# A change to a kernel

A Trainium2 kernel in raw Bass. Each change is traced through the code before it is run; then its result is given, and at the end why.

## The inputs

From the reference program:

~~~python
kernel_name = 'mk_cond_resid_d2_seqx_r2_655991'
_drawn_inputs = setup_inputs
def setup_inputs(seed: int=0):
    np.random.seed(seed)
    _w = jnp.asarray
    def _rec_inputs():
        import jax
        import jax.numpy as jnp
        _rk = jax.random.key(seed)
        x = -0.0003929 + 0.9999 * jax.random.normal(jax.random.fold_in(_rk, 1), (64, 128, 512), jnp.float32)
        _lenS = 128 - jax.random.randint(jax.random.fold_in(_rk, 7), (64,), 0, max(1, 128 // 4) + 1, jnp.int32)
        _lenS2 = 128 - jax.random.randint(jax.random.fold_in(_rk, 8), (64,), 0, max(1, 128 // 4) + 1, jnp.int32)
        itok_B_0_2 = jax.random.randint(jax.random.fold_in(_rk, 11), (64,), 0, 3, jnp.int32)
        itok_B_0_63 = jax.random.randint(jax.random.fold_in(_rk, 12), (64,), 0, 64, jnp.int32)
        return (x, itok_B_0_2, itok_B_0_63)
    x, itok_B_0_2, itok_B_0_63 = _rec_inputs()
    def _L0_cond_setup():
        import jax, jax.numpy as jnp
        import numpy as np
        NEG_INF = -1e+30
        key = jax.random.key(seed)
        k1, k2, k3, k4, k5 = jax.random.split(key, 5)
        B, S, D, A = (16, 512, 512, 128)
        hidden = jax.random.normal(k1, (B, S, D), dtype=jnp.float32)
        W1 = jax.random.normal(k2, (D, A), dtype=jnp.float32) / np.sqrt(D)
        b1 = jax.random.normal(k3, (A,), dtype=jnp.float32) * 0.01
        v = jax.random.normal(k4, (A,), dtype=jnp.float32) / np.sqrt(A)
        prompt_type_ids = jax.random.randint(k5, (B,), 0, 3, dtype=jnp.int32)
        return {'hidden': hidden, 'W1': W1, 'b1': b1, 'v': v, 'prompt_type_ids': prompt_type_ids}
    _L0_cond_all = _L0_cond_setup()
    _L0_cond_in = {k: v for k, v in _L0_cond_all.items() if k in ('W1', 'b1', 'v')}
    del _L0_cond_all
    def _L1_cond_setup():
        import jax, jax.numpy as jnp
        import numpy as np
        NUM_CATEGORIES = 64
        INPUT_DIM = 512
        HIDDEN_DIM = 512
        B = 128
        S = 64
        key = jax.random.key(seed)
        kx, kc, kw = jax.random.split(key, 3)
        x = jax.random.normal(kx, (B, S, INPUT_DIM), dtype=jnp.float32)
        cat_ids = jax.random.randint(kc, (B,), 0, NUM_CATEGORIES, dtype=jnp.int32)
        W = 0.02 * jax.random.normal(kw, (NUM_CATEGORIES, INPUT_DIM, HIDDEN_DIM), dtype=jnp.float32)
        b = jnp.zeros((NUM_CATEGORIES, HIDDEN_DIM), dtype=jnp.float32)
        return {'x': x, 'cat_ids': cat_ids, 'W': W, 'b': b}
    _L1_cond_all = _L1_cond_setup()
    _L1_cond_in = {k: v for k, v in _L1_cond_all.items() if k in ('W', 'b')}
    del _L1_cond_all
    return {'x': x, 'itok_B_0_2': itok_B_0_2, 'itok_B_0_63': itok_B_0_63, 'L0_cond_W1': _L0_cond_in['W1'], 'L0_cond_b1': _L0_cond_in['b1'], 'L0_cond_v': _L0_cond_in['v'], 'L1_cond_W': _L1_cond_in['W'], 'L1_cond_b': _L1_cond_in['b']}
def setup_inputs(seed=0):
    import zlib
    import numpy as np
    out = dict(_drawn_inputs(seed))
    spreads = {'L1_cond_b': (0.0, 0.1)}
    factors = {'L0_cond_W1': 4.115, 'L0_cond_b1': 8.0, 'L0_cond_v': 3.449}
    for name, (base, spread) in spreads.items():
        noise = np.random.default_rng([zlib.crc32(name.encode()), seed]).standard_normal(out[name].shape)
        drawn = base * np.exp(spread * noise) if base else spread * noise
        out[name] = jnp.asarray(drawn.astype(out[name].dtype))
    for name, factor in factors.items():
        out[name] = (out[name] * factor).astype(out[name].dtype)
    return out
~~~

## The kernel

This version passes the check below.

~~~python
from contextlib import ExitStack
import concourse.bass as bass
from concourse import mybir
ALU = mybir.AluOpType
ACT = mybir.ActivationFunctionType
AXIS_X = mybir.AxisListType.X
F32 = mybir.dt.float32
F32R = mybir.dt.float32r
BF16 = mybir.dt.bfloat16
I32 = mybir.dt.int32
MASKED = -1e30
def program(nc, x, types, cats, w1, b1, v, w, bias, out):
    B, S, D = x.shape
    A = w1.shape[1]
    C = w.shape[0]
    P = 128
    assert S == P and A == P and D % P == 0
    DC = D // P
    HALF = DC // 2
    G = 4
    TURN = 2 * G
    GROUPS = B // G
    TURNS = B // TURN
    NX, NW, NZ, NO, NB = TURN, 4, 2, 4, TURN
    ctx = ExitStack()
    with ctx:
        def sb(name, shape, dt):
            return ctx.enter_context(nc.sbuf_tensor(name, shape, dt))
        def bank(name):
            return ctx.enter_context(nc.psum_tensor(name, [P, 512], F32))
        def sem(name):
            return ctx.enter_context(nc.semaphore(name))
        x_sb = [sb(f"x_sb{i}", [P, D], F32) for i in range(NX)]
        z_sb = [sb(f"z_sb{i}", [P, D], F32) for i in range(NZ)]
        z_hi = [sb(f"z_hi{i}", [P, D], F32R) for i in range(NZ)]
        z_lo = [sb(f"z_lo{i}", [P, D], F32R) for i in range(NZ)]
        out_sb = [sb(f"out_sb{i}", [P, D], F32) for i in range(NO)]
        xT_hi = [sb(f"xT_hi{i}", [P, DC, G * S], F32R) for i in range(2)]
        xT_lo = [sb(f"xT_lo{i}", [P, DC, G * S], F32R) for i in range(2)]
        w_raw = [sb(f"w_raw{i}", [P, DC, D], F32) for i in range(NW)]
        w_hi = [sb(f"w_hi{i}", [P, DC, D], F32R) for i in range(2)]
        w_lo = [sb(f"w_lo{i}", [P, DC, D], F32R) for i in range(2)]
        bias_rows = [sb(f"bias_rows{i}", [2, D], F32R) for i in range(NB)]
        attn = sb("attn", [P, G * S], F32)
        probs = sb("probs", [P, G, S], F32)
        mix = sb("mix", [P, G, S], F32)
        mix_hi = [sb(f"mix_hi{i}", [P, G, S], F32R) for i in range(2)]
        mix_lo = [sb(f"mix_lo{i}", [P, G, S], F32R) for i in range(2)]
        neg_max = sb("neg_max", [P, G], F32)
        row_sum = sb("row_sum", [P, G], F32)
        row_div = sb("row_div", [P, G], F32)
        row_scale = sb("row_scale", [P, G], F32)
        w1_raw = sb("w1_raw", [P, DC, A], F32)
        w1_hi = sb("w1_hi", [P, DC, A], F32R)
        w1_lo = sb("w1_lo", [P, DC, A], F32R)
        b1_col = sb("b1_col", [P, 1], F32)
        v_col = sb("v_col", [P, 1], F32)
        v_wide = sb("v_wide", [P, P], F32)
        ident = sb("ident", [P, P], F32)
        ident_bf = sb("ident_bf", [P, P], BF16)
        penalty = sb("penalty", [P, 3, S], BF16)
        ones = sb("ones", [2, P], F32R)
        b_raw = sb("b_raw", [C, D], F32)
        b_hi = sb("b_hi", [C, D], F32R)
        b_lo = sb("b_lo", [C, D], F32R)
        cat_row = sb("cat_row", [1, B], I32)
        type_all = sb("type_all", [P, B], I32)
        is_prefix = sb("is_prefix", [P, B], F32)
        is_postfix = sb("is_postfix", [P, B], F32)
        type_tmp = sb("type_tmp", [P, B], F32)
        type_row = sb("type_row", [1, B], I32)
        row_i = sb("row_i", [P, 2], I32)
        row_f = sb("row_f", [P, 2], F32)
        seen = sb("seen", [P, B], F32)
        b_split = nc.dram_tensor("b_split", (C, 2, D), F32, kind="Internal").ap()
        ps_xT = [bank("ps_xT0"), bank("ps_xT1")]
        ps_mix = bank("ps_mix")
        ps_scores = bank("ps_scores")
        ps_xw = [bank("ps_xw0"), bank("ps_xw1")]
        ps_pz = [bank("ps_pz0"), bank("ps_pz1")]
        small_in = [sem(f"small_in{i}") for i in range(6)]
        x_in = [sem(f"x_in{i}") for i in range(NX)]
        w_in = [sem(f"w_in{i}") for i in range(NW)]
        bias_in = [sem(f"bias_in{i}") for i in range(NB)]
        out_stored = [sem(f"out_stored{i}") for i in range(NO)]
        b_split_stored = sem("b_split_stored")
        pool_step = sem("pool_step")
        consts_ready = sem("consts_ready")
        setup_step = sem("setup_step")
        b_hi_ready = sem("b_hi_ready")
        b_parts_ready = sem("b_parts_ready")
        w1_hi_ready = sem("w1_hi_ready")
        pe_consts_ready = sem("pe_consts_ready")
        xT_done = sem("xT_done")
        xT_hi_ready = sem("xT_hi_ready")
        xT_lo_ready = sem("xT_lo_ready")
        w_hi_ready = sem("w_hi_ready")
        w_lo_ready = sem("w_lo_ready")
        pre_done = sem("pre_done")
        attn_ready = sem("attn_ready")
        scores_done = sem("scores_done")
        neg_max_ready = sem("neg_max_ready")
        exp_ready = sem("exp_ready")
        div_ready = sem("div_ready")
        scale_ready = sem("scale_ready")
        probs_ready = sem("probs_ready")
        probsT_done = sem("probsT_done")
        mix_ready = sem("mix_ready")
        mix_hi_ready = sem("mix_hi_ready")
        mix_lo_ready = sem("mix_lo_ready")
        xw_done = sem("xw_done")
        z_ready = sem("z_ready")
        z_hi_ready = sem("z_hi_ready")
        z_lo_ready = sem("z_lo_ready")
        pz_done = sem("pz_done")
        out_ready = sem("out_ready")
        block = ctx.enter_context(nc.Block())
        def turns(eng, body):
            body(0, 0, True, False)
            with eng.Fori(1, TURNS - 1) as t:
                body(t, TURN * t, False, False)
            body(TURNS - 1, TURN * (TURNS - 1), False, True)
        @block.sync
        def _(sp):
            def load_x(n, slot):
                sp.dma_start(x_sb[slot][:], x[bass.ds(n, 1)].rearrange("a s d -> (a s) d"))\
                    .then_inc(x_in[slot], 16)
            def load_w(cat, slot):
                sp.dma_start(w_raw[slot][:], w[bass.ds(cat, 1)].rearrange("a (c p) h -> p (a c) h", p=P))\
                    .then_inc(w_in[slot], 16)
            def load_bias(cat, slot):
                sp.dma_start(bias_rows[slot][:].bitcast(F32), b_split[bass.ds(cat, 1)].rearrange("a t h -> (a t) h"))\
                    .then_inc(bias_in[slot], 16)
            sp.dma_start(cat_row[:], cats.rearrange("(a n) -> a n", a=1)).then_inc(small_in[0], 16)
            load_x(0, 0)
            sp.dma_start(w1_raw[:], w1.rearrange("(c p) a -> p c a", p=P)).then_inc(small_in[1], 16)
            load_x(1, 1)
            load_x(2, 2)
            load_x(3, 3)
            sp.dma_start(b1_col[:], b1.rearrange("(p a) -> p a", a=1)).then_inc(small_in[2], 16)
            sp.dma_start(v_col[:], v.rearrange("(p a) -> p a", a=1)).then_inc(small_in[3], 16)
            sp.dma_start(type_all[:], types.rearrange("(a n) -> a n", a=1).to_broadcast([P, B]))\
                .then_inc(small_in[4], 16)
            sp.dma_start(b_raw[:], bias).then_inc(small_in[5], 16)
            sp.wait_ge(small_in[0], 16)
            first_cats = [sp.value_load(cat_row[0:1, k:k + 1], min_val=0, max_val=C - 1) for k in range(NW)]
            load_w(first_cats[0], 0)
            load_x(4, 4)
            load_w(first_cats[1], 1)
            load_x(5, 5)
            load_x(6, 6)
            load_w(first_cats[2], 2)
            load_w(first_cats[3], 3)
            sp.wait_ge(b_parts_ready, 1)
            sp.dma_start(b_split[:, 0, :], b_hi[:].bitcast(F32)).then_inc(b_split_stored, 16)
            sp.dma_start(b_split[:, 1, :], b_lo[:].bitcast(F32)).then_inc(b_split_stored, 16)
            sp.wait_ge(b_split_stored, 32)
            for k in range(NW):
                load_bias(first_cats[k], k)
            def body(t, k0, first, last):
                for s in range(TURN):
                    k = k0 + s
                    if not (last and s + NW >= TURN):
                        cat = sp.value_load(cat_row[0:1, bass.ds(k + NW, 1)], min_val=0, max_val=C - 1)
                    if not first or s >= 2:
                        sp.wait_ge(out_ready, k - 1)
                        sp.dma_start(out[bass.ds(k - 2, 1)].rearrange("a s d -> (a s) d"),
                                     out_sb[(s - 2) % NO][:]).then_inc(out_stored[(s - 2) % NO], 16)
                    if not (last and s + NX - 1 >= TURN):
                        if not first or s >= 1:
                            sp.wait_ge(z_ready, k)
                        load_x(k + NX - 1, (s - 1) % NX)
                    if not (last and s + NW >= TURN):
                        sp.wait_ge(w_lo_ready, 2 * k + 2)
                        load_w(cat, s % NW)
                        load_bias(cat, (s + NW) % NB)
            turns(sp, body)
            for k in (B - 2, B - 1):
                sp.wait_ge(out_ready, k + 1)
                sp.dma_start(out[k], out_sb[k % NO][:]).then_inc(out_stored[k % NO], 16)
            for slot in range(NO):
                sp.wait_ge(out_stored[slot], 16 * (B // NO))
        @block.gpsimd
        def _(pool):
            nc.gpsimd.memset(ident[:], 0.0).then_inc(pool_step, 1)
            nc.gpsimd.memset(ident_bf[:], 0.0).then_inc(pool_step, 1)
            nc.gpsimd.memset(penalty[:], 0.0).then_inc(pool_step, 1)
            pool.wait_ge(pool_step, 3)
            nc.gpsimd.affine_select(out=ident[:], in_=ident[:], compare_op=ALU.not_equal, fill=1.0, base=0,
                                    pattern=[[-1, P]], channel_multiplier=1).then_inc(consts_ready, 1)
            nc.gpsimd.affine_select(out=ident_bf[:], in_=ident_bf[:], compare_op=ALU.not_equal, fill=1.0,
                                    base=0, pattern=[[-1, P]], channel_multiplier=1).then_inc(consts_ready, 1)
            nc.gpsimd.affine_select(out=penalty[:, 0, :], in_=penalty[:, 0, :], compare_op=ALU.is_ge,
                                    fill=MASKED, base=0, pattern=[[-1, S]], channel_multiplier=1)\
                .then_inc(consts_ready, 1)
            nc.gpsimd.affine_select(out=penalty[:, 1, :], in_=penalty[:, 1, :], compare_op=ALU.is_ge,
                                    fill=MASKED, base=0, pattern=[[1, S]], channel_multiplier=-1)\
                .then_inc(consts_ready, 1)
            nc.gpsimd.affine_select(out=penalty[:, 2, :], in_=penalty[:, 2, :], compare_op=ALU.not_equal,
                                    fill=MASKED, base=0, pattern=[[-1, S]], channel_multiplier=1)\
                .then_inc(consts_ready, 1)
            nc.gpsimd.iota(row_i[:, 0:1], pattern=[[0, 1]], base=2 - S, channel_multiplier=1)\
                .then_inc(consts_ready, 1)
            nc.gpsimd.iota(row_i[:, 1:2], pattern=[[0, 1]], base=1, channel_multiplier=-1)\
                .then_inc(consts_ready, 1)
        @block.scalar
        def _(act):
            def split_xT_hi(n, slot, q):
                act.wait_ge(xT_done, n + 1)
                nc.scalar.activation(xT_hi[q][:, :, slot * S:(slot + 1) * S],
                                     ps_xT[slot % 2][:].rearrange("p (c s) -> p c s", c=DC), ACT.Copy)\
                    .then_inc(xT_hi_ready, 1)
            def split_w_hi(raw, slot, half):
                h = slice(half * HALF, (half + 1) * HALF)
                nc.scalar.activation(w_hi[slot][:, h, :], w_raw[raw][:, h, :], ACT.Copy)\
                    .then_inc(w_hi_ready, 1)
            def tanh_group(g):
                act.wait_ge(pre_done, g + 1)
                nc.scalar.activation(attn[:], ps_mix[:], ACT.Tanh, bias=b1_col[:]).then_inc(attn_ready, 1)
            def exp_group(g):
                act.wait_ge(neg_max_ready, g + 1)
                for i in range(G):
                    last = nc.scalar.activation(probs[:, i, :], ps_scores[:, i * S:(i + 1) * S], ACT.Exp,
                                                bias=neg_max[:, i:i + 1], accum_out=row_sum[:, i:i + 1])
                last.then_inc(exp_ready, 1)
            def split_z_hi(k, s):
                act.wait_ge(z_ready, k + 1)
                nc.scalar.activation(z_hi[s % NZ][:], z_sb[s % NZ][:], ACT.Copy).then_inc(z_hi_ready, 1)
            def copy_out(k, s):
                act.wait_ge(pz_done, k + 1)
                nc.scalar.activation(out_sb[s % NO][:], ps_pz[s % 2][:], ACT.Copy).then_inc(out_ready, 1)
            act.wait_ge(small_in[1], 16)
            nc.scalar.activation(w1_hi[:], w1_raw[:], ACT.Copy).then_inc(w1_hi_ready, 1)
            for i in range(G):
                split_xT_hi(i, i, 0)
            act.wait_ge(small_in[2], 16)
            tanh_group(0)
            act.wait_ge(small_in[5], 16)
            nc.scalar.activation(b_hi[:], b_raw[:], ACT.Copy).then_inc(b_hi_ready, 1)
            act.wait_ge(w_in[0], 16)
            split_w_hi(0, 0, 0)
            split_w_hi(0, 0, 1)
            exp_group(0)
            def body(t, k0, first, last):
                for s in range(TURN):
                    k, b, q = k0 + s, s % G, s // G
                    nxt = k - b + G
                    g = 2 * t + q
                    no_next = last and q == 1
                    no_w = last and s == TURN - 1
                    if not no_w:
                        act.wait_ge(w_in[(s + 1) % NW], 16 * ((TURN // NW) * t + (s + 1) // NW + 1))
                        if not first or s >= 1:
                            act.wait_ge(xw_done, k)
                            act.wait_ge(w_lo_ready, 2 * k)
                        split_w_hi((s + 1) % NW, (s + 1) % 2, 0)
                    if b == 1:
                        act.wait_ge(mix_ready, g + 1)
                        if not first:
                            act.wait_ge(pz_done, k - 5)
                        nc.scalar.activation(mix_hi[q][:], mix[:], ACT.Copy).then_inc(mix_hi_ready, 1)
                    if b == 0 and not no_next:
                        if not first or q == 1:
                            act.wait_ge(xw_done, k)
                        split_xT_hi(nxt, 0, 1 - q)
                    if b == 1 and not no_next:
                        split_xT_hi(nxt + 2, 2, 1 - q)
                    if not first or s >= 1:
                        if not first or s >= 1 + NZ:
                            act.wait_ge(pz_done, k - 2)
                        split_z_hi(k - 1, (s - 1) % TURN)
                    if b == 3 and not no_next:
                        exp_group(g + 1)
                    if not first or s >= 2:
                        if not first or s >= 2 + NO:
                            act.wait_ge(out_stored[(s - 2) % NO],
                                        16 * ((TURN // NO) * t + (s - 2) // NO))
                        copy_out(k - 2, (s - 2) % TURN)
                    if b == 2 and not no_next:
                        tanh_group(g + 1)
                    if not no_w:
                        split_w_hi((s + 1) % NW, (s + 1) % 2, 1)
                    if b == 0 and not no_next:
                        split_xT_hi(nxt + 1, 1, 1 - q)
                    if b == 1 and not no_next:
                        split_xT_hi(nxt + 3, 3, 1 - q)
            turns(act, body)
            act.wait_ge(out_stored[(B - 2) % NO], 16 * (B // NO - 1))
            copy_out(B - 2, TURN - 2)
            split_z_hi(B - 1, TURN - 1)
            act.wait_ge(out_stored[(B - 1) % NO], 16 * (B // NO - 1))
            copy_out(B - 1, TURN - 1)
        @block.vector
        def _(dve):
            def split_xT_lo(n, slot, q):
                dve.wait_ge(xT_hi_ready, n + 1)
                part = slice(slot * S, (slot + 1) * S)
                nc.vector.tensor_tensor(xT_lo[q][:, :, part],
                                        ps_xT[slot % 2][:].rearrange("p (c s) -> p c s", c=DC),
                                        xT_hi[q][:, :, part].bitcast(F32), ALU.subtract)\
                    .then_inc(xT_lo_ready, 1)
            def split_w_lo(n, raw, slot, half):
                dve.wait_ge(w_hi_ready, 2 * n + half + 1)
                h = slice(half * HALF, (half + 1) * HALF)
                nc.vector.tensor_tensor(w_lo[slot][:, h, :], w_raw[raw][:, h, :],
                                        w_hi[slot][:, h, :].bitcast(F32), ALU.subtract)\
                    .then_inc(w_lo_ready, 1)
            def max_group(g):
                dve.wait_ge(scores_done, g + 1)
                nc.vector.tensor_reduce(neg_max[:], ps_scores[:].rearrange("p (b l) -> p b l", b=G),
                                        AXIS_X, ALU.max, negate=True).then_inc(neg_max_ready, 1)
            def scale_group(g):
                dve.wait_ge(exp_ready, g + 1)
                nc.vector.tensor_tensor(row_div[:], row_sum[:], seen[:, bass.ds(G * g, G)], ALU.mult)\
                    .then_inc(div_ready, 1)
                dve.wait_ge(div_ready, g + 1)
                nc.vector.reciprocal(row_scale[:], row_div[:]).then_inc(scale_ready, 1)
                dve.wait_ge(scale_ready, g + 1)
                nc.vector.tensor_tensor(probs[:], probs[:],
                                        row_scale[:].rearrange("p (b a) -> p b a", a=1).to_broadcast([P, G, S]),
                                        ALU.mult).then_inc(probs_ready, 1)
            def make_z(k, s):
                dve.wait_ge(xw_done, k + 1)
                nc.vector.tensor_tensor(z_sb[s % NZ][:], ps_xw[s % 2][:], x_sb[s % NX][:], ALU.add)\
                    .then_inc(z_ready, 1)
            def split_z_lo(k, s):
                dve.wait_ge(z_hi_ready, k + 1)
                nc.vector.tensor_tensor(z_lo[s % NZ][:], z_sb[s % NZ][:], z_hi[s % NZ][:].bitcast(F32),
                                        ALU.subtract).then_inc(z_lo_ready, 1)
            def make_mix(g):
                dve.wait_ge(probsT_done, g + 1)
                nc.vector.tensor_tensor(mix[:], ps_mix[:].rearrange("p (b j) -> p b j", b=G),
                                        ident[:].rearrange("p (a j) -> p a j", a=1).to_broadcast([P, G, S]),
                                        ALU.add).then_inc(mix_ready, 1)
            def split_mix_lo(g, q):
                dve.wait_ge(mix_hi_ready, g + 1)
                nc.vector.tensor_tensor(mix_lo[q][:], mix[:], mix_hi[q][:].bitcast(F32), ALU.subtract)\
                    .then_inc(mix_lo_ready, 1)
            nc.vector.memset(ones[:].bitcast(F32), 1.0).then_inc(pe_consts_ready, 1)
            dve.wait_ge(w1_hi_ready, 1)
            nc.vector.tensor_tensor(w1_lo[:], w1_raw[:], w1_hi[:].bitcast(F32), ALU.subtract)\
                .then_inc(pe_consts_ready, 1)
            for i in range(G):
                split_xT_lo(i, i, 0)
            dve.wait_ge(small_in[3], 16)
            nc.vector.tensor_copy(v_wide[:], v_col[:].to_broadcast([P, P])).then_inc(pe_consts_ready, 1)
            dve.wait_ge(small_in[4], 16)
            dve.wait_ge(consts_ready, 7)
            nc.vector.tensor_scalar(is_prefix[:], type_all[:], 0.0, None, ALU.is_equal).then_inc(setup_step, 1)
            nc.vector.tensor_scalar(is_postfix[:], type_all[:], 1.0, None, ALU.is_equal).then_inc(setup_step, 1)
            nc.vector.tensor_copy(row_f[:], row_i[:]).then_inc(setup_step, 1)
            dve.wait_ge(setup_step, 3)
            nc.vector.tensor_scalar(type_tmp[:], is_prefix[:], -2.0, 2.0, ALU.mult, ALU.add).then_inc(setup_step, 1)
            dve.wait_ge(setup_step, 4)
            nc.vector.tensor_tensor(type_row[:], type_tmp[0:1, :], is_postfix[0:1, :], ALU.subtract)\
                .then_inc(pe_consts_ready, 1)
            nc.vector.tensor_scalar(is_prefix[:], is_prefix[:], row_f[:, 0:1], float(S - 1), ALU.mult, ALU.add)\
                .then_inc(setup_step, 1)
            dve.wait_ge(setup_step, 5)
            nc.vector.scalar_tensor_tensor(seen[:], is_postfix[:], row_f[:, 1:2], is_prefix[:],
                                           ALU.mult, ALU.add).then_inc(setup_step, 1)
            dve.wait_ge(b_hi_ready, 1)
            nc.vector.tensor_tensor(b_lo[:], b_raw[:], b_hi[:].bitcast(F32), ALU.subtract)\
                .then_inc(b_parts_ready, 1)
            max_group(0)
            split_w_lo(0, 0, 0, 0)
            split_w_lo(0, 0, 0, 1)
            dve.wait_ge(setup_step, 6)
            scale_group(0)
            def body(t, k0, first, last):
                for s in range(TURN):
                    k, b, q = k0 + s, s % G, s // G
                    nxt = k - b + G
                    g = 2 * t + q
                    no_next = last and q == 1
                    no_w = last and s == TURN - 1
                    if not first or s >= 1:
                        make_z(k - 1, (s - 1) % TURN)
                    if b == 1:
                        make_mix(g)
                    if not no_w:
                        split_w_lo(k + 1, (s + 1) % NW, (s + 1) % 2, 0)
                    if b < 2 and not no_next:
                        split_xT_lo(nxt + 2 * b, 2 * b, 1 - q)
                    if b == 1:
                        split_mix_lo(g, q)
                    if not first or s >= 1:
                        split_z_lo(k - 1, (s - 1) % TURN)
                    if b == 3 and not no_next:
                        scale_group(g + 1)
                    if not no_w:
                        split_w_lo(k + 1, (s + 1) % NW, (s + 1) % 2, 1)
                    if b < 2 and not no_next:
                        split_xT_lo(nxt + 2 * b + 1, 2 * b + 1, 1 - q)
                    if b == 2 and not no_next:
                        max_group(g + 1)
            turns(dve, body)
            make_z(B - 1, TURN - 1)
            split_z_lo(B - 1, TURN - 1)
        @block.tensor
        def _(pe):
            def transpose_x(n, slot, uses, free):
                pe.wait_ge(x_in[uses[0]], uses[1])
                if free:
                    pe.wait_ge(xT_lo_ready, n - 1)
                for c in range(DC):
                    last = nc.tensor.transpose(ps_xT[slot % 2][:, c * S:(c + 1) * S],
                                               x_sb[uses[0]][:, c * P:(c + 1) * P], ident[:])
                last.then_inc(xT_done, 1)
            def hidden_group(g, q):
                pe.wait_ge(xT_lo_ready, G * g + G)
                passes = [(w1_hi, xT_hi), (w1_hi, xT_lo), (w1_lo, xT_hi)]
                for c in range(DC):
                    for i, (wp, xp) in enumerate(passes):
                        last = nc.tensor.matmul(ps_mix[:], wp[:, c, :], xp[q][:, c, :],
                                                start=(c == 0 and i == 0), stop=(c == DC - 1 and i == 2))
                last.then_inc(pre_done, 1)
            def scores_group(g):
                kinds = [pe.value_load(type_row[0:1, bass.ds(G * g + i, 1)], min_val=0, max_val=2)
                         for i in range(G)]
                pe.wait_ge(attn_ready, g + 1)
                nc.tensor.matmul(ps_scores[:], v_wide[:], attn[:], start=True, stop=False)
                for i in range(G):
                    last = nc.tensor.matmul(
                        ps_scores[:, i * S:(i + 1) * S], ident_bf[:],
                        penalty[:, bass.ds(kinds[i], 1), :].rearrange("p a l -> p (a l)"),
                        start=False, stop=(i == G - 1))
                last.then_inc(scores_done, 1)
            def xw_half(s, q, slot, half):
                y, ws = ps_xw[s % 2], s % 2
                for c in range(half * HALF, (half + 1) * HALF):
                    xs = slice(slot * S, (slot + 1) * S)
                    nc.tensor.matmul(y[:], xT_hi[q][:, c, xs], w_hi[ws][:, c, :], start=(c == 0), stop=False)
                    nc.tensor.matmul(y[:], xT_hi[q][:, c, xs], w_lo[ws][:, c, :], start=False, stop=False)
                    last = nc.tensor.matmul(y[:], xT_lo[q][:, c, xs], w_hi[ws][:, c, :],
                                            start=False, stop=(c == DC - 1))
                return last
            def pz(k, s, bias_count, first):
                q, b = s // G, s % G
                pe.wait_ge(bias_in[s % NB], bias_count)
                if not first:
                    pe.wait_ge(out_ready, k - 1)
                o, js = ps_pz[s % 2], slice(b, b + 1)
                mh = mix_hi[q][:, js, :].rearrange("p a j -> p (a j)")
                ml = mix_lo[q][:, js, :].rearrange("p a j -> p (a j)")
                nc.tensor.matmul(o[:], ones[:], bias_rows[s % NB][:], start=True, stop=False)
                pe.wait_ge(z_lo_ready, k + 1)
                nc.tensor.matmul(o[:], mh, z_hi[s % NZ][:], start=False, stop=False)
                nc.tensor.matmul(o[:], mh, z_lo[s % NZ][:], start=False, stop=False)
                nc.tensor.matmul(o[:], ml, z_hi[s % NZ][:], start=False, stop=True).then_inc(pz_done, 1)
            pe.wait_ge(consts_ready, 7)
            for i in range(G):
                transpose_x(i, i, (i, 16), i >= 2)
            pe.wait_ge(pe_consts_ready, 4)
            hidden_group(0, 0)
            scores_group(0)
            def body(t, k0, first, last):
                for s in range(TURN):
                    k, b, q = k0 + s, s % G, s // G
                    nxt = k - b + G
                    g = 2 * t + q
                    no_next = last and q == 1
                    def next_transpose(i):
                        slot_x = (G * (1 - q) + i) % NX
                        transpose_x(nxt + i, i, (slot_x, 16 * (t + q + 1)), True)
                    if b < 2 and not no_next:
                        next_transpose(2 * b)
                    if b == 2 and not no_next:
                        pe.wait_ge(mix_ready, g + 1)
                        hidden_group(g + 1, 1 - q)
                    if not first or s >= 2:
                        pe.wait_ge(z_ready, k - 1)
                    pe.wait_ge(w_lo_ready, 2 * k + 1)
                    xw_half(s, q, b, 0)
                    if b < 2 and not no_next:
                        next_transpose(2 * b + 1)
                    if b == 2 and not no_next:
                        pe.wait_ge(exp_ready, g + 1)
                        scores_group(g + 1)
                    pe.wait_ge(w_lo_ready, 2 * k + 2)
                    xw_half(s, q, b, 1).then_inc(xw_done, 1)
                    if b == 0:
                        pe.wait_ge(probs_ready, g + 1)
                        for i in range(G):
                            end = nc.tensor.transpose(ps_mix[:, i * S:(i + 1) * S], probs[:, i, :], ident[:])
                        end.then_inc(probsT_done, 1)
                    if b == 1:
                        pe.wait_ge(mix_lo_ready, g + 1)
                    if not first or s >= 1:
                        pz(k - 1, (s - 1) % TURN, 16 * (t if s == 0 else t + 1), first and s <= 2)
            turns(pe, body)
            pz(B - 1, TURN - 1, 16 * TURNS, False)
_INS = ["x", "itok_B_0_2", "itok_B_0_63", "L0_cond_W1", "L0_cond_b1", "L0_cond_v", "L1_cond_W", "L1_cond_b"]
def kernel(**inputs):
    import numpy as np
    import concourse.bacc as bacc
    from concourse.bass_utils import run_bass_kernel_spmd
    nc = bacc.Bacc("TRN2", target_bir_lowering=False, num_devices=1)
    arrays, args = {}, []
    for name in _INS:
        a = np.ascontiguousarray(inputs[name])
        arrays[f"in_{name}"] = a
        args.append(nc.dram_tensor(f"in_{name}", a.shape, mybir.dt.from_np(a.dtype), kind="ExternalInput").ap())
    out = nc.dram_tensor("out", arrays["in_x"].shape, F32, kind="ExternalOutput").ap()
    program(nc, *args, out)
    r = run_bass_kernel_spmd(nc, [arrays], core_ids=[0])
    return r.results[0]["out"]
~~~

## The check

Each version is built for the chip and then run in the instruction-level simulator with its race detector on. The run must end, and the outputs must be finite and agree with the reference within bounds. A version can fail by a data race, a semaphore race, a deadlock, NaN or inf, wrong values, a read of memory that it has not written, or a refusal by the build. The simulator fills memory that was never written with NaN and refuses most reads of bytes that still belong to an earlier tile. The race detector takes semaphore waits and drains, with what follows from them, as order. Queue order serves between TensorE's matmuls and transposes, except in the row-tile case below; on another engine it does not order a compute instruction's write after an earlier compute instruction's read, whatever the distance. It also counts as data races, when nothing orders them, two engines on one PSUM bank and 32-partition quadrant, reads included; two matmuls from different row tiles of one tiling mode into one bank and quadrant; and two Pool instructions in which different Q7 cores both read or both write the same 16 partitions, the cores being counted from each operand's start partition. A wait on an engine's compute instruction covers its earlier compute instructions. Most reads of SBUF or PSUM bytes last written under another tensor's name are refused, padding included.

## Change 1, to the kernel above

~~~diff
--- before.py
+++ after.py
@@ -21,7 +21,7 @@
     TURN = 2 * G
     GROUPS = B // G
     TURNS = B // TURN
-    NX, NW, NZ, NO, NB = TURN, 4, 2, 4, TURN
+    NX, NW, NZ, NO, NB = TURN, 4, 2, 2, TURN
     ctx = ExitStack()
     with ctx:
         def sb(name, shape, dt):
@@ -38,8 +38,8 @@
         xT_hi = [sb(f"xT_hi{i}", [P, DC, G * S], F32R) for i in range(2)]
         xT_lo = [sb(f"xT_lo{i}", [P, DC, G * S], F32R) for i in range(2)]
         w_raw = [sb(f"w_raw{i}", [P, DC, D], F32) for i in range(NW)]
-        w_hi = [sb(f"w_hi{i}", [P, DC, D], F32R) for i in range(2)]
-        w_lo = [sb(f"w_lo{i}", [P, DC, D], F32R) for i in range(2)]
+        w_hi = [sb(f"w_hi{i}", [P, DC, D], F32R) for i in range(NW)]
+        w_lo = [sb(f"w_lo{i}", [P, DC, D], F32R) for i in range(NW)]
         bias_rows = [sb(f"bias_rows{i}", [2, D], F32R) for i in range(NB)]
         attn = sb("attn", [P, G * S], F32)
         probs = sb("probs", [P, G, S], F32)
@@ -133,49 +133,57 @@
                     .then_inc(bias_in[slot], 16)
             sp.dma_start(cat_row[:], cats.rearrange("(a n) -> a n", a=1)).then_inc(small_in[0], 16)
             load_x(0, 0)
-            sp.dma_start(w1_raw[:], w1.rearrange("(c p) a -> p c a", p=P)).then_inc(small_in[1], 16)
             load_x(1, 1)
             load_x(2, 2)
             load_x(3, 3)
+            sp.dma_start(w1_raw[:], w1.rearrange("(c p) a -> p c a", p=P)).then_inc(small_in[1], 16)
+            sp.wait_ge(small_in[0], 16)
+            first_cats = [sp.value_load(cat_row[0:1, k:k + 1], min_val=0, max_val=C - 1) for k in range(NW + 2)]
+            load_w(first_cats[0], 0)
             sp.dma_start(b1_col[:], b1.rearrange("(p a) -> p a", a=1)).then_inc(small_in[2], 16)
             sp.dma_start(v_col[:], v.rearrange("(p a) -> p a", a=1)).then_inc(small_in[3], 16)
             sp.dma_start(type_all[:], types.rearrange("(a n) -> a n", a=1).to_broadcast([P, B]))\
                 .then_inc(small_in[4], 16)
+            load_w(first_cats[1], 1)
             sp.dma_start(b_raw[:], bias).then_inc(small_in[5], 16)
-            sp.wait_ge(small_in[0], 16)
-            first_cats = [sp.value_load(cat_row[0:1, k:k + 1], min_val=0, max_val=C - 1) for k in range(NW)]
-            load_w(first_cats[0], 0)
             load_x(4, 4)
-            load_w(first_cats[1], 1)
             load_x(5, 5)
+            load_w(first_cats[2], 2)
             load_x(6, 6)
-            load_w(first_cats[2], 2)
             load_w(first_cats[3], 3)
             sp.wait_ge(b_parts_ready, 1)
             sp.dma_start(b_split[:, 0, :], b_hi[:].bitcast(F32)).then_inc(b_split_stored, 16)
             sp.dma_start(b_split[:, 1, :], b_lo[:].bitcast(F32)).then_inc(b_split_stored, 16)
+            for k in range(2):
+                sp.wait_ge(w_lo_ready, 2 * k + 2)
+                load_w(first_cats[NW + k], k)
             sp.wait_ge(b_split_stored, 32)
-            for k in range(NW):
+            for k in range(G):
                 load_bias(first_cats[k], k)
             def body(t, k0, first, last):
                 for s in range(TURN):
                     k = k0 + s
-                    if not (last and s + NW >= TURN):
-                        cat = sp.value_load(cat_row[0:1, bass.ds(k + NW, 1)], min_val=0, max_val=C - 1)
-                    if not first or s >= 2:
-                        sp.wait_ge(out_ready, k - 1)
-                        sp.dma_start(out[bass.ds(k - 2, 1)].rearrange("a s d -> (a s) d"),
-                                     out_sb[(s - 2) % NO][:]).then_inc(out_stored[(s - 2) % NO], 16)
+                    has_w = not (last and s + NW + 2 >= TURN)
+                    has_bias = not (last and s + G >= TURN)
+                    if has_w:
+                        w_cat = sp.value_load(cat_row[0:1, bass.ds(k + NW + 2, 1)], min_val=0, max_val=C - 1)
+                    if has_bias:
+                        bias_cat = sp.value_load(cat_row[0:1, bass.ds(k + G, 1)], min_val=0, max_val=C - 1)
                     if not (last and s + NX - 1 >= TURN):
                         if not first or s >= 1:
                             sp.wait_ge(z_ready, k)
                         load_x(k + NX - 1, (s - 1) % NX)
-                    if not (last and s + NW >= TURN):
-                        sp.wait_ge(w_lo_ready, 2 * k + 2)
-                        load_w(cat, s % NW)
-                        load_bias(cat, (s + NW) % NB)
+                    if not first or s >= 3:
+                        sp.wait_ge(out_ready, k - 2)
+                        sp.dma_start(out[bass.ds(k - 3, 1)].rearrange("a s d -> (a s) d"),
+                                     out_sb[(s - 3) % NO][:]).then_inc(out_stored[(s - 3) % NO], 16)
+                    if has_bias:
+                        load_bias(bias_cat, (s + G) % NB)
+                    if has_w:
+                        sp.wait_ge(w_lo_ready, 2 * k + 6)
+                        load_w(w_cat, (s + 2) % NW)
             turns(sp, body)
-            for k in (B - 2, B - 1):
+            for k in range(B - 3, B):
                 sp.wait_ge(out_ready, k + 1)
                 sp.dma_start(out[k], out_sb[k % NO][:]).then_inc(out_stored[k % NO], 16)
             for slot in range(NO):
@@ -210,9 +218,9 @@
                 nc.scalar.activation(xT_hi[q][:, :, slot * S:(slot + 1) * S],
                                      ps_xT[slot % 2][:].rearrange("p (c s) -> p c s", c=DC), ACT.Copy)\
                     .then_inc(xT_hi_ready, 1)
-            def split_w_hi(raw, slot, half):
+            def split_w_hi(slot, half):
                 h = slice(half * HALF, (half + 1) * HALF)
-                nc.scalar.activation(w_hi[slot][:, h, :], w_raw[raw][:, h, :], ACT.Copy)\
+                nc.scalar.activation(w_hi[slot][:, h, :], w_raw[slot][:, h, :], ACT.Copy)\
                     .then_inc(w_hi_ready, 1)
             def tanh_group(g):
                 act.wait_ge(pre_done, g + 1)
@@ -229,67 +237,68 @@
             def copy_out(k, s):
                 act.wait_ge(pz_done, k + 1)
                 nc.scalar.activation(out_sb[s % NO][:], ps_pz[s % 2][:], ACT.Copy).then_inc(out_ready, 1)
+            for i in range(G):
+                split_xT_hi(i, i, 0)
             act.wait_ge(small_in[1], 16)
             nc.scalar.activation(w1_hi[:], w1_raw[:], ACT.Copy).then_inc(w1_hi_ready, 1)
-            for i in range(G):
-                split_xT_hi(i, i, 0)
+            act.wait_ge(w_in[0], 16)
+            split_w_hi(0, 0)
+            split_w_hi(0, 1)
             act.wait_ge(small_in[2], 16)
             tanh_group(0)
+            act.wait_ge(w_in[1], 16)
+            split_w_hi(1, 0)
+            split_w_hi(1, 1)
             act.wait_ge(small_in[5], 16)
             nc.scalar.activation(b_hi[:], b_raw[:], ACT.Copy).then_inc(b_hi_ready, 1)
-            act.wait_ge(w_in[0], 16)
-            split_w_hi(0, 0, 0)
-            split_w_hi(0, 0, 1)
-            exp_group(0)
             def body(t, k0, first, last):
                 for s in range(TURN):
                     k, b, q = k0 + s, s % G, s // G
                     nxt = k - b + G
                     g = 2 * t + q
-                    no_next = last and q == 1
-                    no_w = last and s == TURN - 1
-                    if not no_w:
-                        act.wait_ge(w_in[(s + 1) % NW], 16 * ((TURN // NW) * t + (s + 1) // NW + 1))
-                        if not first or s >= 1:
-                            act.wait_ge(xw_done, k)
-                            act.wait_ge(w_lo_ready, 2 * k)
-                        split_w_hi((s + 1) % NW, (s + 1) % 2, 0)
-                    if b == 1:
-                        act.wait_ge(mix_ready, g + 1)
-                        if not first:
-                            act.wait_ge(pz_done, k - 5)
-                        nc.scalar.activation(mix_hi[q][:], mix[:], ACT.Copy).then_inc(mix_hi_ready, 1)
-                    if b == 0 and not no_next:
+                    has_next = not (last and q == 1)
+                    has_w = not (last and s + 2 >= TURN)
+                    if b == 3 and has_next:
+                        tanh_group(g + 1)
+                    if has_w:
+                        act.wait_ge(w_in[(s + 2) % NW], 16 * ((TURN // NW) * t + (s + 2) // NW + 1))
+                        if not first or s >= 2:
+                            act.wait_ge(xw_done, k - 1)
+                        split_w_hi((s + 2) % NW, 0)
+                    if b == 0:
+                        exp_group(g)
+                    if b == 0 and has_next:
                         if not first or q == 1:
                             act.wait_ge(xw_done, k)
                         split_xT_hi(nxt, 0, 1 - q)
-                    if b == 1 and not no_next:
+                    if b == 1 and has_next:
                         split_xT_hi(nxt + 2, 2, 1 - q)
+                    if b == 2:
+                        act.wait_ge(mix_ready, g + 1)
+                        if not first:
+                            act.wait_ge(pz_done, k - 6)
+                        nc.scalar.activation(mix_hi[q][:], mix[:], ACT.Copy).then_inc(mix_hi_ready, 1)
                     if not first or s >= 1:
                         if not first or s >= 1 + NZ:
                             act.wait_ge(pz_done, k - 2)
                         split_z_hi(k - 1, (s - 1) % TURN)
-                    if b == 3 and not no_next:
-                        exp_group(g + 1)
-                    if not first or s >= 2:
-                        if not first or s >= 2 + NO:
-                            act.wait_ge(out_stored[(s - 2) % NO],
-                                        16 * ((TURN // NO) * t + (s - 2) // NO))
-                        copy_out(k - 2, (s - 2) % TURN)
-                    if b == 2 and not no_next:
-                        tanh_group(g + 1)
-                    if not no_w:
-                        split_w_hi((s + 1) % NW, (s + 1) % 2, 1)
-                    if b == 0 and not no_next:
+                    if not first or s >= 3:
+                        if not first or s >= 3 + NO:
+                            act.wait_ge(out_stored[(s - 3) % NO],
+                                        16 * ((TURN // NO) * t + (s - 3) // NO))
+                        copy_out(k - 3, (s - 3) % TURN)
+                    if has_w:
+                        split_w_hi((s + 2) % NW, 1)
+                    if b == 0 and has_next:
                         split_xT_hi(nxt + 1, 1, 1 - q)
-                    if b == 1 and not no_next:
+                    if b == 1 and has_next:
                         split_xT_hi(nxt + 3, 3, 1 - q)
             turns(act, body)
-            act.wait_ge(out_stored[(B - 2) % NO], 16 * (B // NO - 1))
-            copy_out(B - 2, TURN - 2)
+            act.wait_ge(pz_done, B - NZ)
             split_z_hi(B - 1, TURN - 1)
-            act.wait_ge(out_stored[(B - 1) % NO], 16 * (B // NO - 1))
-            copy_out(B - 1, TURN - 1)
+            for k in range(B - 3, B):
+                act.wait_ge(out_stored[k % NO], 16 * (k // NO))
+                copy_out(k, k % TURN)
         @block.vector
         def _(dve):
             def split_xT_lo(n, slot, q):
@@ -299,10 +308,10 @@
                                         ps_xT[slot % 2][:].rearrange("p (c s) -> p c s", c=DC),
                                         xT_hi[q][:, :, part].bitcast(F32), ALU.subtract)\
                     .then_inc(xT_lo_ready, 1)
-            def split_w_lo(n, raw, slot, half):
+            def split_w_lo(n, slot, half):
                 dve.wait_ge(w_hi_ready, 2 * n + half + 1)
                 h = slice(half * HALF, (half + 1) * HALF)
-                nc.vector.tensor_tensor(w_lo[slot][:, h, :], w_raw[raw][:, h, :],
+                nc.vector.tensor_tensor(w_lo[slot][:, h, :], w_raw[slot][:, h, :],
                                         w_hi[slot][:, h, :].bitcast(F32), ALU.subtract)\
                     .then_inc(w_lo_ready, 1)
             def max_group(g):
@@ -337,13 +346,15 @@
                 nc.vector.tensor_tensor(mix_lo[q][:], mix[:], mix_hi[q][:].bitcast(F32), ALU.subtract)\
                     .then_inc(mix_lo_ready, 1)
             nc.vector.memset(ones[:].bitcast(F32), 1.0).then_inc(pe_consts_ready, 1)
+            for i in range(G):
+                split_xT_lo(i, i, 0)
             dve.wait_ge(w1_hi_ready, 1)
             nc.vector.tensor_tensor(w1_lo[:], w1_raw[:], w1_hi[:].bitcast(F32), ALU.subtract)\
                 .then_inc(pe_consts_ready, 1)
-            for i in range(G):
-                split_xT_lo(i, i, 0)
             dve.wait_ge(small_in[3], 16)
             nc.vector.tensor_copy(v_wide[:], v_col[:].to_broadcast([P, P])).then_inc(pe_consts_ready, 1)
+            split_w_lo(0, 0, 0)
+            split_w_lo(0, 0, 1)
             dve.wait_ge(small_in[4], 16)
             dve.wait_ge(consts_ready, 7)
             nc.vector.tensor_scalar(is_prefix[:], type_all[:], 0.0, None, ALU.is_equal).then_inc(setup_step, 1)
@@ -359,40 +370,43 @@
             dve.wait_ge(setup_step, 5)
             nc.vector.scalar_tensor_tensor(seen[:], is_postfix[:], row_f[:, 1:2], is_prefix[:],
                                            ALU.mult, ALU.add).then_inc(setup_step, 1)
+            split_w_lo(1, 1, 0)
+            split_w_lo(1, 1, 1)
             dve.wait_ge(b_hi_ready, 1)
             nc.vector.tensor_tensor(b_lo[:], b_raw[:], b_hi[:].bitcast(F32), ALU.subtract)\
                 .then_inc(b_parts_ready, 1)
             max_group(0)
-            split_w_lo(0, 0, 0, 0)
-            split_w_lo(0, 0, 0, 1)
             dve.wait_ge(setup_step, 6)
-            scale_group(0)
             def body(t, k0, first, last):
                 for s in range(TURN):
                     k, b, q = k0 + s, s % G, s // G
                     nxt = k - b + G
                     g = 2 * t + q
-                    no_next = last and q == 1
-                    no_w = last and s == TURN - 1
+                    has_next = not (last and q == 1)
+                    has_w = not (last and s + 2 >= TURN)
                     if not first or s >= 1:
                         make_z(k - 1, (s - 1) % TURN)
-                    if b == 1:
+                    if b == 1 and has_next:
+                        split_xT_lo(nxt + 1, 1, 1 - q)
+                    if b == 2 and has_next:
+                        split_xT_lo(nxt + 3, 3, 1 - q)
+                    if b == 2:
                         make_mix(g)
-                    if not no_w:
-                        split_w_lo(k + 1, (s + 1) % NW, (s + 1) % 2, 0)
-                    if b < 2 and not no_next:
-                        split_xT_lo(nxt + 2 * b, 2 * b, 1 - q)
-                    if b == 1:
+                    if has_w:
+                        split_w_lo(k + 2, (s + 2) % NW, 0)
+                    if b == 0:
+                        scale_group(g)
+                    if b == 0 and has_next:
+                        split_xT_lo(nxt, 0, 1 - q)
+                    if b == 1 and has_next:
+                        split_xT_lo(nxt + 2, 2, 1 - q)
+                    if b == 2:
                         split_mix_lo(g, q)
                     if not first or s >= 1:
                         split_z_lo(k - 1, (s - 1) % TURN)
-                    if b == 3 and not no_next:
-                        scale_group(g + 1)
-                    if not no_w:
-                        split_w_lo(k + 1, (s + 1) % NW, (s + 1) % 2, 1)
-                    if b < 2 and not no_next:
-                        split_xT_lo(nxt + 2 * b + 1, 2 * b + 1, 1 - q)
-                    if b == 2 and not no_next:
+                    if has_w:
+                        split_w_lo(k + 2, (s + 2) % NW, 1)
+                    if b == 3 and has_next:
                         max_group(g + 1)
             turns(dve, body)
             make_z(B - 1, TURN - 1)
@@ -427,7 +441,7 @@
                         start=False, stop=(i == G - 1))
                 last.then_inc(scores_done, 1)
             def xw_half(s, q, slot, half):
-                y, ws = ps_xw[s % 2], s % 2
+                y, ws = ps_xw[s % 2], s % NW
                 for c in range(half * HALF, (half + 1) * HALF):
                     xs = slice(slot * S, (slot + 1) * S)
                     nc.tensor.matmul(y[:], xT_hi[q][:, c, xs], w_hi[ws][:, c, :], start=(c == 0), stop=False)
@@ -459,37 +473,38 @@
                     k, b, q = k0 + s, s % G, s // G
                     nxt = k - b + G
                     g = 2 * t + q
-                    no_next = last and q == 1
+                    has_next = not (last and q == 1)
                     def next_transpose(i):
                         slot_x = (G * (1 - q) + i) % NX
                         transpose_x(nxt + i, i, (slot_x, 16 * (t + q + 1)), True)
-                    if b < 2 and not no_next:
+                    if b < 2 and has_next:
                         next_transpose(2 * b)
-                    if b == 2 and not no_next:
-                        pe.wait_ge(mix_ready, g + 1)
-                        hidden_group(g + 1, 1 - q)
                     if not first or s >= 2:
                         pe.wait_ge(z_ready, k - 1)
                     pe.wait_ge(w_lo_ready, 2 * k + 1)
                     xw_half(s, q, b, 0)
-                    if b < 2 and not no_next:
+                    if b < 2 and has_next:
                         next_transpose(2 * b + 1)
-                    if b == 2 and not no_next:
+                    if b == 2 and has_next:
+                        pe.wait_ge(mix_ready, g + 1)
+                        hidden_group(g + 1, 1 - q)
+                    if b == 3 and has_next:
                         pe.wait_ge(exp_ready, g + 1)
                         scores_group(g + 1)
                     pe.wait_ge(w_lo_ready, 2 * k + 2)
                     xw_half(s, q, b, 1).then_inc(xw_done, 1)
-                    if b == 0:
+                    if b == 1:
                         pe.wait_ge(probs_ready, g + 1)
                         for i in range(G):
                             end = nc.tensor.transpose(ps_mix[:, i * S:(i + 1) * S], probs[:, i, :], ident[:])
                         end.then_inc(probsT_done, 1)
-                    if b == 1:
+                    if b == 2:
                         pe.wait_ge(mix_lo_ready, g + 1)
-                    if not first or s >= 1:
-                        pz(k - 1, (s - 1) % TURN, 16 * (t if s == 0 else t + 1), first and s <= 2)
+                    if not first or s >= 2:
+                        pz(k - 2, (s - 2) % TURN, 16 * (t if s < 2 else t + 1), first and s <= 3)
             turns(pe, body)
-            pz(B - 1, TURN - 1, 16 * TURNS, False)
+            for k in (B - 2, B - 1):
+                pz(k, k % TURN, 16 * TURNS, False)
 _INS = ["x", "itok_B_0_2", "itok_B_0_63", "L0_cond_W1", "L0_cond_b1", "L0_cond_v", "L1_cond_W", "L1_cond_b"]
 def kernel(**inputs):
     import numpy as np
~~~

### Trace

1. Hunks in order.
 - NO goes 4→2: two `out_sb` slots and two `out_stored` semaphores.
 - `w_hi`, `w_lo` go from 2 to NW=4 buffers.
 - SP: loads reordered, six first cats, elements 4 and 5 of W loaded in setup; body loads W for k+6, bias for k+4, x for k+7, and stores k-3.
 - ACT: raw and split slots merged; W split two ahead; exp at b=0, mix_hi at b=2, tanh at b=3, copy_out(k-3); new tail.
 - DVE: W split two ahead, scale at b=0, xT_lo in b=0..2, mix at b=2, max at b=3.
 - PE: `ws = s % NW`, hidden mid b=2, scores at b=3, probs transposes at b=1, pz(k-2); tail pz of 62 and 63.

2. Space, bytes per partition. x_sb 16384; z_sb, z_hi, z_lo 12288; out_sb 4096; xT 32768; w_raw, w_hi, w_lo 98304; bias_rows 16384: 180224. attn, probs, mix 6144; mix_hi, mix_lo 8192; four small columns 64; w1 parts 6144; b1_col and v_col 8: 200776. v_wide 512, ident 512, ident_bf 256, penalty 768, ones 512: 203336. b parts 6144: 209480. Six rows of 256 give 211016; row_i, row_f and seen add 272: 211288. The Trainium skill's SBUF page gives 224 KiB less 16 KiB of DMA scratch, about 208 KiB. Headroom is about 1,500 bytes; rounding the few small columns up to 32 bytes costs under 200. It fits, narrowly.

3. Setup cycles? SP issues w1, w[0], w[1] and b_raw before `wait_ge(b_parts_ready, 1)`. ACT does xT_hi 0..3, w1_hi, split 0, then tanh(0), which needs hidden_group(0), hence pe_consts 4. DVE supplies that with ones, w1_lo, v_wide, type_row; `split_w_lo(0,..)` before type_row needs w_hi_ready 2, made before tanh. `split_w_lo(1,..)` needs 4, after tanh, but type_row is already out. Then b_hi, b_lo, b_parts. SP's w_lo_ready 2 and 4 follow. exp(0) now sits in body s=0, with scale(0) after it. No cycle.

4. W slots. At step k ACT writes w_hi[(s+2)%4] for k+2, previously element k-2. `wait_ge(xw_done, k - 1)` covers xw(k-2), which itself waited w_lo_ready 2(k-2)+2, so DVE's read of the old w_hi is also ordered although the explicit w_lo wait went. s=0,1 of the first turn write fresh slots 2,3; s=2 needs xw_done 1. w_in count: k=10 (t=1,s=2) uses slot 0, 16*(2+1+1)=64; element 12 is the fourth there. DVE waits 2(k+2)+half+1, matching four setup increments. PE reads slot s%4 after 2k+1 and 2k+2.

5. w_raw. SP puts k+6 in slot (s+2)%4 after `w_lo_ready >= 2k + 6`, exactly both halves of element k+2. Setup fills 4 and 5 after 2 and 4. In the last turn s=0,1 load 62 and 63. cat_row indices reach at most 63.

6. Bias and x. Bias k+4 reuses the slot of k-4. Before it, out_ready k-2 means copy_out(k-3), so pz(k-3) and pz(k-4) finished; at k=4 that is out_ready 2, at k<4 slots 4..7 are fresh. pz(k-2) waits 16t for s<2, otherwise 16(t+1): right for its own turn. x for k+7 reuses k-1 after z_ready k.

7. Output with NO=2. copy_out(m=k-3) needs m//2 earlier stores: the formula is 4t+(s-3)//2. At t=1,s=0, m=5: 4-2=2, stores 1 and 3. Correct. First s=5, m=2: 1. Tail k=61: 30 stores (1..59), 62: 31 including 60, 63: 31 including 61. SP stores 60 at step 63 and 61..63 after, one per out_ready. The final count is 512 per semaphore; the Trainium skill does not say a maximum value.

8. ps_pz: pz(m) waits out_ready m-1, i.e. copy_out(m-2); skipped only for m=0,1 (`first and s <= 3`). z_hi for k-1 waits pz_done k-2, so pz(k-3) has released it; z_lo follows through z_hi_ready. Tail `pz_done >= 62` covers pz(61).

9. z_sb same-engine reuse. make_z(k-1) overwrites what split_z_lo(k-3) read on DVE, and queue order does not serve. Formerly xw_done k followed a pz that waited z_lo_ready k-2; now the pz before xw_done k is pz(k-4), which waits only k-3. Is that order lost? ACT's split_z_hi(k-2) waits z_ready k-1, whose make_z(k-2) stands after split_z_lo(k-3) on DVE and so covers it. DVE then waits z_hi_ready k-1 in split_z_lo(k-2) before make_z(k-1). Closed by that round trip. ACT's read is covered by z_hi_ready too.

10. Attention buffers.
 - exp(g) at b=0 overwrites probs, row_sum: ACT waited mix_ready g at b=2 of the prior group, past probsT(g-1), probs_ready and both reads. row_scale is covered by the same chain through exp_ready.
 - neg_max: max(g+1) waits scores_done g+2, whose PE group waited exp_ready g+1.
 - ps_scores: the same wait covers ACT, and exp waited for DVE's max.
 - ps_mix: hidden(g+1) waits mix_ready g+1; probsT(g+1) comes after scores(g+1), which waited attn_ready g+2, so tanh's read is past.
 - attn: tanh(g+1) waits pre_done, later on PE than scores(g).
 - mix: make_mix(g) waits probsT_done, and PE had waited mix_lo_ready g one group earlier; that covers DVE's own read.
 - mix_hi[q]: the last reader from group g-2 is element k-7 when k=4g+2, so pz_done k-6 is exact. At k=10 that is 4. mix_lo inherits it.

11. xT. At b=0 ACT waits xw_done k before writing xT_hi[1-q]; all group g-1 reads are over, and xT_lo inherits it. DVE increments for nxt at b=0, nxt+1 and nxt+2 at b=1, nxt+3 at b=2: in order. transpose(nxt+3) at PE b=1 waits xT_lo_ready nxt+2, i.e. nxt+1, which DVE does early in b=1 from ACT's last item of b=0. hidden at b=2 needs nxt+3, done before make_mix. ps_xT banks alternate under n-1.

12. Cycles in the body.
 - b=0: ACT split_w, exp, xT_hi; DVE split_w, scale, xT_lo: the same order. neg_max came at the previous b=3.
 - b=1: DVE's early xT_lo(nxt+1) rests on PE's mid b=0 transpose. PE's probsT needs the b=0 scale; its pz(k-2) needs out_ready k-3, from ACT step k-1.
 - b=2: DVE make_mix needs PE's b=1 end; ACT mix_hi follows; PE mix_lo wait follows hidden. ACT does not wait on PE's b=2 end before mix_hi.
 - b=3: ACT tanh needs hidden at b=2; PE scores needs it, DVE max ends the step.
 - Stores: copy_out(k-3) wants the store of k-5, issued in SP step k-2, which needs only w_lo_ready up to step k-3.
 - Tail: split_z_hi(63), copy 61, PE pz(62) needs out_ready 61 (copy 60), pz(63) needs 62. It drains.

13. No fault emerges. The riskiest new access is z_sb reuse with pz delayed by one step, closed by `dve.wait_ge(z_hi_ready, k + 1)` after ACT's z_ready wait. Next is the SBUF total with about 1,500 bytes spare. Values are unchanged in arithmetic. The forecast is a pass, with small doubt on space and on a missed ordering.

Verdict before the run: it passes the check (chance of passing: 88 in 100).

### Result

The version passed the check.

## Why change 1 passed

A near version failed with a data race:

~~~text
RaceCondition: Single-core race (core 0)
WRITE(z_hi1) without proper synchronization with prior op READ(z_hi1) which is PE instruction #1608, but this WRITE is only synchronized with PE instructions through #1604.
Prior Instruction I-3195 :  PE Matmult out=[dt.float32@ps_pz1_set:[[512, 128], [1, 512]]] in=[dt.float32r@z_hi1_set:[[512, 128], [1, 512]], dt.float32r@mix_lo1_set+128:[[512, 128], [1, 128]]] start_tensor_calc=False stop_tensor_calc=True tile_size=(128, 128) tile_position=(0, 0)  update:S[pz_done]++1
[cut]
~~~

From that version to this one:

~~~diff
--- before.py
+++ after.py
@@ -295,4 +295,5 @@
                         split_xT_hi(nxt + 3, 3, 1 - q)
             turns(act, body)
+            act.wait_ge(pz_done, B - NZ)
             split_z_hi(B - 1, TURN - 1)
             for k in range(B - 3, B):
~~~

The fragile place is ACT's tail. `split_z_hi(B - 1, TURN - 1)` writes `z_hi1`, last read by `pz(61)`. The old tail ran `copy_out(B - 2, TURN - 2)` first, and its wait for `pz_done` 63 covered that read. The change moves the split ahead of the copies and delays PE to `pz(k - 2)`, so `pz(61)` follows `xw_half` of element 63.

Without the added line, ACT has only `pz_done` 61, from body step 63, and `z_ready` 64. The latter implies `xw_done` 64, which stands before `pz(61)`. This fits the message: synchronized through PE #1604, with the read at #1608. Four matmuls of `pz(61)` fill that gap. The named operands, `z_hi1`, `mix_lo1` at +128 and `ps_pz1`, match its last matmul.

`act.wait_ge(pz_done, B - NZ)` waits for 62, exactly the completion of `pz(61)`. `split_z_lo(63)` inherits the order through `z_hi_ready`. The deciding rule, that a write on another engine needs a wait covering the earlier read, comes from the message. The PSUM skill page says engine-attached updates fire on completion, which makes the `pz_done` wait meaningful. Chip behaviour was not run.

The trace in hindsight. The forecast was right. Step 8 decided it: "Tail `pz_done >= 62` covers pz(61)", the line whose absence failed in the near version. Step 12 is false in "which needs only w_lo_ready up to step k-3": before that store SP also waits for `z_ready` k-2 in `load_x`'s branch and for `out_ready` k-4. Both come from earlier work, so no cycle follows. The pass settles the space doubt of step 2 and the `z_sb` ordering doubt of step 9 for the build and simulator.

To carry over. When a software pipeline's consumer is delayed a step and its epilogue reordered, recount the buffer-release wait of each epilogue write; a wait in the old epilogue's earlier copy may have supplied it.
